# A change to a kernel

A Trainium2 kernel in raw Bass. Each change is traced through the code before it is run; then its result is given, and at the end why.

## The inputs

From the reference program:

~~~python
kernel_name = 'mk_seq_postln_d1_jaxref_r8_6d6125'
~~~

The reference program's inputs, by name, type and shape:

~~~text
L0_attn_x: float32 [16, 512, 128]
L0_attn_w_qkv: float32 [384, 128]
L0_attn_w_proj: float32 [128, 128]
L0_attn_q_norm_w: float32 [8]
L0_attn_k_norm_w: float32 [8]
L0_ffn_w_q: float32 [2048, 128]
L0_ffn_keys: float32 [8, 32, 2, 128]
L0_ffn_expert_down: float32 [1024, 128]
L0_ffn_expert_up: float32 [1024, 128]
L0_ffn_norm_w: float32 [128]
~~~

## The kernel

This version passes the check below. Parts that the changes do not touch are left out, as marked.

~~~python
import concourse.bass as bass
from concourse import mybir
from contextlib import ExitStack
from itertools import islice
class Signal:
    def __init__(self, sem, per_batch, seed=0):
        self.sem, self.per_batch, self.seed = sem, per_batch, seed
    def value(self, b, n):
        assert self.seed + n >= 1 or (isinstance(b, int) and b * self.per_batch + self.seed + n >= 1)
        return b * self.per_batch + (self.seed + n)
def attention_then_peer_layer(nc, x, w_qkv, w_proj, q_norm_w, k_norm_w, w_q, keys, expert_down, expert_up,
                              norm_w, rope_table, out):
    fp32, bf16, fp16, u16, i32 = (
        mybir.dt.float32, mybir.dt.bfloat16, mybir.dt.float16, mybir.dt.uint16, mybir.dt.int32)
    ALU, ACT, AX = mybir.AluOpType, mybir.ActivationFunctionType, mybir.AxisListType
    P = 128
    BATCH, T, D = x.shape
    NT = T // P
    NH, HD = 16, 8
    NPAIR = NH // 2
    SLOTS = 8
    SCALE = float(HD) ** -0.5
    H, NK, TOPK = keys.shape[0], keys.shape[1], 8
    NEXP = expert_down.shape[0]
    NHI = NEXP // P
    NCAND = 20
    SAFE_SCORE = 64.0
    LN_EPS, RMS_EPS = 1e-5, 1e-6
    NEG = -1e30
    KC_AT = [0, 512, 1024, 896]
    PCOLS = 1280
    UNITS = 5 * 2
    NG = NH // 4
    ctx = ExitStack()
    with ctx:
        def sb(name, shape, dt):
            return ctx.enter_context(nc.sbuf_tensor(name, shape, dt))
        def pb(name):
            return ctx.enter_context(nc.psum_tensor(name, [P, 512], fp32))
        def sem(name):
            return ctx.enter_context(nc.semaphore(name))
        ident = sb("ident", [P, P], fp32)
        ident_b = sb("ident_b", [P, P], bf16)
        causal = sb("causal", [P, P], bf16)
        cand_no = sb("cand_no", [P, NCAND, TOPK], u16)
        wqkvT = sb("wqkvT", [P, 3 * D], fp32)
        wprojT = sb("wprojT", [P, D], fp32)
        simW = sb("simW", [P, 2, H, NK], fp32)
        downT = sb("downT", [P, NEXP], fp32)
        up = sb("up", [P, NHI, D], fp32)
        normw = sb("normw", [P, 1], fp32)
        far = sb("far", [P, 1], i32)
        cosw = sb("cosw", [P, NT, 2, HD], fp32)
        sinw = sb("sinw", [P, NT, 2, HD], fp32)
        spare_out = sb("spare_out", [1, 2], fp32)
        xa = sb("xa", [P, NT, D], fp32)
        xr = sb("xr", [P, NT, D], fp32)
        xT = sb("xT", [P, T], fp32)
        qk_a = sb("qk_a", [P, 2, 2, NH, HD], fp32)
        qk_n = sb("qk_n", [P, 2, 2, NH, HD], fp32)
        qk_u = sb("qk_u", [P, 2, 2, NH, HD], fp32)
        AT_NORM2, AT_QK, AT_NORM1 = slice(0, NT), slice(NT, NT + 64), slice(NT + 64, NT + 64 + 2 * NT)
        qk_ms = sb("qk_ms", [P, 64 + 3 * NT], fp32)
        qk_rs = sb("qk_rs", [P, 64 + 3 * NT], fp32)
        qk_t = sb("qk_t", [P, 64 + 3 * NT], fp32)
        stack = sb("stack", [P, 2, 2, NH, SLOTS, HD], bf16)
        qT = sb("qT", [P, NPAIR, T], bf16)
        kT = [sb("kT_even", [P, NPAIR, T], bf16), sb("kT_odd", [P, NPAIR, T], bf16)]
        vp = sb("vp", [P, NT, NH, HD + 1], fp32)
        prob = sb("prob", [P, 4, PCOLS], fp32)
        xn = sb("xn", [P, T], fp32)
        rden = sb("rden", [P, NT, 4], fp32)
        r2 = sb("r2", [P, NT, D], fp32)
        o = r2[:, :, :].rearrange("p t (h d) -> p t h d", h=NH)
        r1 = xr
        stats = sb("stats", [P, NT, 6], fp32)
        mv = [sb("mv1", [P, NT, 2], fp32), sb("mv2", [P, NT, 2], fp32)]
        var, rs = (a[:, AT_NORM1].rearrange("p (i t) -> p i t", i=2) for a in (qk_ms, qk_rs))
        shift1 = sb("shift1", [P, NT], fp32)
        shift2 = sb("shift2", [P, NT], fp32)
        y_new = sb("y_new", [P, NT, D], fp32)
        y = sb("y", [P, NT, D], fp32)
        yi = sb("yi", [P, NT, D], fp32)
        oT = oTn = yi[:, :, :].rearrange("p t d -> p (t d)")
        sims = sb("sims", [P, 2, 2, H, NK], fp32)
        topv = sb("topv", [P, NT, 2, H, TOPK], fp32)
        topi = sb("topi", [P, NT, 2, H, TOPK], u16)
        i12 = sb("i12", [P, 2, H, TOPK], fp16)
        candv = sb("candv", [P, 2, H, NCAND], fp32)
        cande = sb("cande", [P, 2, H, NCAND], fp16)
        fsel = sb("fsel", [P, NT, H, TOPK], fp32)
        psel = sb("psel", [P, 2, H, TOPK], u16)
        gat = sb("gat", [P, 2, H, NCAND, TOPK], fp16)
        qk_r = gat[:, :, :, :, :].rearrange("p a h c k -> p (a h c k)").bitcast(fp32)[:, 0:512]\
            .rearrange("p (s t h d) -> p s t h d", s=2, t=2, h=NH)
        esel = sb("esel", [P, NT, H * TOPK], fp32)
        elo = esel[:, :, :].rearrange("p t k -> p (t k)").bitcast(u16).rearrange("p (a t c) -> p a t c", a=2, c=2)
        ehi = sb("ehi", [P, 2, P, 2], u16)
        wpart = sb("wpart", [P, 3, 2, P, 2], bf16)
        lo_no = sb("lo_no", [P, P], u16)
        hi_no = sb("hi_no", [P, 2 * NHI], u16)
# ... lines 102 to 124 left out
        S = [pb("S0"), pb("S1")]
        OV = pb("OV")
        A = pb("A")
        F = [pb("F0"), pb("F1")]
        G = [pb("G0"), pb("G1")]
        def stacked(bank):
            return bank[:, :].bitcast(bf16).rearrange("p (j t) -> p j t", j=NPAIR)
        w_loaded, const_done, zero_done = sem("w_loaded"), sem("const_done"), sem("zero_done")
        set_tr, set_ev, set_mm, set_w = sem("set_tr"), sem("set_ev"), sem("set_mm"), sem("set_w")
        waits_passed = sem("waits_passed")
        ROOT_STEPS = 11
        def signal(name, per_batch, seed=0):
            return Signal(sem(name), per_batch, seed)
# ... lines 138 to 154 left out
        qT_done = signal("qT_done", NT)
        kT_done = signal("kT_done", NT)
        s_ready = signal("s_ready", NG * UNITS)
        exp_done = signal("exp_done", NG * UNITS, 2)
        pv_done = signal("pv_done", NG, 1)
# ... lines 160 to 197 left out
        A_USES = [(f"o{g}", [(o_done, g + 1)]) for g in range(NG)]
        A_USES += [("oTn", [(oTn_done, 1)]), ("proj", [(ln1, 1)])]
        C_USES = [("xT", [(xT_done, 1)])]
        C_USES += [(f"qkv{t}", [(v_done, t + 1)]) for t in range(NT)]
        for t in range(NT):
            C_USES += [(f"Q{t}", [(qT_done, t + 1)]), (f"K{t}", [(kT_done, t + 1)])]
        F_USES = [("xn", [(xn_done, 1)])]
        F_USES += [(f"sims{t}", [(sims_done, t + 1)]) for t in range(NT)]
        F_USES += [("sel", [(dec, 2)])]
        F_USES += [(f"hid{c}", [(hid_done, c + 1)]) for c in range(NHI)]
        def pass_wait(eng):
            eng.sem_inc(waits_passed, 1)
        def number(uses, use):
            return [name for name, _ in uses].index(use)
        def wait_read(eng, b, uses, i):
            for s, n in uses[i][1]:
                eng.wait_ge(s.sem, s.value(b, n - s.per_batch if i < 0 else n))
        def a_filled(b, use):
            return a_ready.value(b, number(A_USES, use) + 1)
        def wait_a_empty(eng, b, use):
            wait_read(eng, b, A_USES, number(A_USES, use) - 1)
        def bank_c(use):
            return S[number(C_USES, use) % 2]
        def c_filled(b, use):
            return c_ready.value(b, number(C_USES, use) + 1)
        def wait_c_empty(eng, b, use):
            i = number(C_USES, use) - 2
            if i < 0:
                eng.wait_ge(exp_done.sem, exp_done.value(b, 0))
            else:
                wait_read(eng, b, C_USES, i)
        def bank_f(use):
            return F[number(F_USES, use) % 2]
        def f_filled(b, use):
            return f_ready.value(b, number(F_USES, use) + 1)
        def wait_f_empty(eng, b, use):
            wait_read(eng, b, F_USES, number(F_USES, use) - 2)
        SCORES = [[(0, 0, 0)], [(0, 1, 0), (0, 3, 384)], [(0, 2, 0), (1, 2, 256)],
                  [(1, 0, 0)], [(1, 1, 0), (1, 3, 384)]]
        SIMS_UNIT = 4
        SELECTION_STEP = 34
        WEIGHT_STEPS = list(range(1, 9)) + list(range(13, 29))
        block = ctx.enter_context(nc.Block())
        @block.sync
        def _(sp):
            loads = [
# ... lines 244 to 249 left out
                (normw[:, :], norm_w.rearrange("(p a) -> p a", a=1)),
                (qkw[:, 0, :], q_norm_w.rearrange("(a n) -> a n", a=1).to_broadcast([P, HD])),
                (qkw[:, 1, :], k_norm_w.rearrange("(a n) -> a n", a=1).to_broadcast([P, HD])),
                (rope[:, :, :, :], rope_table.rearrange("(t p) c d -> p t c d", p=P)),
            ]
            for dst, src in loads:
                sp.dma_start(dst, src).then_inc(w_loaded, 16)
            def load_xa(b):
                sp.dma_start(xa[:, :, :], x[b].rearrange("(t p) d -> p t d", p=P)).then_inc(xa_loaded.sem, 16)
            def load_xr(b):
                sp.dma_start(xr[:, :, :], x[b].rearrange("(t p) d -> p t d", p=P)).then_inc(xr_loaded.sem, 16)
            def store(b):
                sp.wait_ge(out_ready.sem, out_ready.value(b, 1))
                sp.dma_start(out[b].rearrange("(t p) d -> p t d", p=P), r2[:, :, :]).then_inc(out_stored.sem, 16)
            def next_xa(b):
                sp.wait_ge(c_ready.sem, c_filled(b, "xT"))
                load_xa(b + 1)
            def next_xr(b):
                sp.wait_ge(ln1.sem, ln1.value(b, ln1.per_batch))
                load_xr(b + 1)
# ... lines 270 to 285 left out
        def _(pool):
            pool.memset(ident[:, :], 0.0).then_inc(zero_done, 1)
            pool.memset(ident_b[:, :], 0.0).then_inc(zero_done, 1)
            pool.memset(causal[:, :], 0.0).then_inc(zero_done, 1)
            pool.wait_ge(zero_done, 3)
            for m in (ident, ident_b):
                pool.affine_select(out=m[:, :], in_=m[:, :], compare_op=ALU.not_equal, fill=1.0, base=0,
                                   pattern=[[-1, P]], channel_multiplier=1).then_inc(const_done, 1)
            pool.affine_select(out=causal[:, :], in_=causal[:, :], compare_op=ALU.is_ge, fill=NEG, base=0,
                               pattern=[[1, P]], channel_multiplier=-1).then_inc(const_done, 1)
            pool.iota(cand_no[:, :, :], pattern=[[1, NCAND], [0, TOPK]], base=0, channel_multiplier=0).then_inc(const_done, 1)
            pool.iota(lo_no[:, :], pattern=[[1, P]], base=0, channel_multiplier=0).then_inc(const_done, 1)
            for i in range(2):
                rows, own, other = slice(64 * i, 64 * i + 64), slice(NHI * i, NHI * i + NHI), slice(NHI - NHI * i, 2 * NHI - NHI * i)
                pool.wait_ge(const_done, 5 + 2 * i)
                pool.iota(hi_no[rows, own], pattern=[[P, NHI]], base=0, channel_multiplier=0).then_inc(const_done, 1)
                pool.wait_ge(const_done, 6 + 2 * i)
                pool.iota(hi_no[rows, other], pattern=[[0, NHI]], base=NEXP, channel_multiplier=0).then_inc(const_done, 1)
            pool.wait_ge(const_done, 9)
            def rotate(b, half):
                pool.wait_ge(qn_done.sem, qn_done.value(b, half + 1))
                pool.wait_ge(stack_done.sem, stack_done.value(b, half))
                for i in range(2):
                    for dst, tab in ((qk_a, cosw), (qk_u, sinw)):
                        w = tab[:, 2 * half + i].unsqueeze(2).to_broadcast([P, 2, NH, HD])
                        pool.tensor_tensor(dst[:, :, i], qk_n[:, :, i], w, ALU.mult).then_inc(rope_done.sem, 1)
                pool.wait_ge(rope_done.sem, rope_done.value(b, 4 * half + 4))
                a, u, r = (x[:, :, :, :, :].rearrange("p s t h d -> p (s t h) d") for x in (qk_a, qk_u, qk_r))
                pool.tensor_tensor(r[:, :, 0:4], a[:, :, 0:4], u[:, :, 4:8], ALU.subtract).then_inc(rot_done.sem, 1)
                pool.tensor_tensor(r[:, :, 4:8], a[:, :, 4:8], u[:, :, 0:4], ALU.add).then_inc(rot_done.sem, 1)
            def split(b, half):
                st = stack[:, :, :, :, :, :].rearrange("p s t h c d -> p (s t h) c d")
                u, r = (x[:, :, :, :, :].rearrange("p s t h d -> p (s t h) d") for x in (qk_u, qk_r))
                pool.wait_ge(first_done.sem, first_done.value(b, half + 1))
                pool.tensor_tensor(u, r, st[:, :, 2, :], ALU.subtract).then_inc(rest_done.sem, 1)
                pool.wait_ge(second_done.sem, second_done.value(b, half + 1))
                pool.tensor_tensor(st[:, 0:32, 4, :], u[:, 0:32], st[:, 0:32, 5, :], ALU.subtract)
                pool.tensor_tensor(st[:, 32:64, 0, :], u[:, 32:64], st[:, 32:64, 5, :], ALU.subtract)\
                    .then_inc(stack_done.sem, 1)
            def candidates(b, t):
# ... lines 326 to 333 left out
                for dst, one, two in ((candv, topv[:, t, 0], topv[:, t, 1]), (cande, i12[:, 0], i12[:, 1])):
                    c = dst[:, t % 2]
                    pool.tensor_tensor(c[:, :, 0:8], one[:, :, 0:1].to_broadcast([P, H, 8]), two, ALU.add)
                    pool.tensor_tensor(c[:, :, 8:12], one[:, :, 1:2].to_broadcast([P, H, 4]), two[:, :, 0:4],
                                       ALU.add)
                    pool.tensor_tensor(c[:, :, 12:16].rearrange("p h (a b) -> p h a b", a=2),
                                       one[:, :, 2:4].unsqueeze(3).to_broadcast([P, H, 2, 2]),
                                       two[:, :, 0:2].unsqueeze(2).to_broadcast([P, H, 2, 2]), ALU.add)
                    last = pool.tensor_tensor(c[:, :, 16:20], one[:, :, 4:8],
                                              two[:, :, 0:1].to_broadcast([P, H, 4]), ALU.add)
                last.then_inc(cand_done.sem, 1)
            def gather(b, t):
                pool.wait_ge(hotc_done.sem, hotc_done.value(b, t + 1))
                g = gat[:, t % 2]
                pool.tensor_tensor(g, g, cande[:, t % 2].unsqueeze(3).to_broadcast([P, H, NCAND, TOPK]), ALU.mult)\
                    .then_inc(gat_done.sem, 1)
                pool.wait_ge(gat_done.sem, gat_done.value(b, 2 * t + 1))
                pool.tensor_tensor(g[:, :, 0:10], g[:, :, 0:10], g[:, :, 10:20], ALU.add)\
                    .then_inc(gat_done.sem, 1)
            def keep_rows(b):
                pool.wait_ge(ln1.sem, ln1.value(b, ln1.per_batch))
                pool.wait_ge(ln2.sem, ln2.value(b, 1 - ln2.per_batch))
                pass_wait(pool)
                pool.tensor_copy(y[:, :, :], y_new[:, :, :]).then_inc(kept.sem, 1)
            def iteration(b, late, older, nxt):
# ... lines 359 to 367 left out
                if nxt is not None:
                    for half in range(2):
                        rotate(nxt, half)
                        split(nxt, half)
                if late is not None:
                    keep_rows(late)
# ... lines 374 to 382 left out
        def _(act):
            act.wait_ge(w_loaded, 160)
            spare_in = normw[0:1, 0:1]
            def normed(b):
                act.wait_ge(f_ready.sem, f_filled(b, "xn"))
                bank = bank_f("xn")
                act.activation(xn[:, :], bank[:, :], ACT.Copy, scale=normw[:, 0:1]).then_inc(xn_done.sem, 1)
            def similarities(b, t):
                act.wait_ge(f_ready.sem, f_filled(b, f"sims{t}"))
                act.wait_ge(top1_done.sem, top1_done.value(b, t - 1))
                bank = bank_f(f"sims{t}")
                act.activation(sims[:, t % 2].rearrange("p s h k -> p (s h k)"), bank[:, :], ACT.Copy)\
                    .then_inc(sims_done.sem, 1)
            def hidden(b, c):
                act.wait_ge(f_ready.sem, f_filled(b, f"hid{c}"))
                bank = bank_f(f"hid{c}")
                act.activation(hid[:, c, :], bank[:, :], ACT.Gelu).then_inc(hid_done.sem, 1)
            def taken_qkv(b, t):
                act.wait_ge(c_ready.sem, c_filled(b, f"qkv{t}"))
                bank = bank_c(f"qkv{t}")
                act.wait_ge(rot_done.sem, rot_done.value(b, t // 2 * 2))
                sides = bank[:, 0:2 * D].rearrange("p (s h d) -> p s h d", s=2, h=NH)
                act.activation(qk_a[:, :, t % 2], sides, ACT.Square)
                act.activation(qk_n[:, :, t % 2], sides, ACT.Copy).then_inc(sq_done.sem, 1)
                act.activation(vp[:, t, :, 0:HD], bank[:, 2 * D:3 * D].rearrange("p (h d) -> p h d", h=NH), ACT.Copy)\
                    .then_inc(v_done.sem, 1)
            def first_parts(b, half):
                st = stack[:, :, :, :, :, :].rearrange("p s t h c d -> p (s t h) c d")
                r = qk_r[:, :, :, :, :].rearrange("p s t h d -> p (s t h) d").unsqueeze(2)\
                    .to_broadcast([P, 64, 3, HD])
                act.wait_ge(rot_done.sem, rot_done.value(b, 2 * half + 2))
                act.activation(st[:, 0:32, 0:3, :], r[:, 0:32], ACT.Copy)
                act.activation(st[:, 32:64, 2:5, :], r[:, 32:64], ACT.Copy).then_inc(first_done.sem, 1)
            def second_parts(b, half):
                st = stack[:, :, :, :, :, :].rearrange("p s t h c d -> p (s t h) c d")
                u = qk_u[:, :, :, :, :].rearrange("p s t h d -> p (s t h) d").unsqueeze(2)\
                    .to_broadcast([P, 64, 2, HD])
                act.wait_ge(rest_done.sem, rest_done.value(b, half + 1))
                act.activation(st[:, 0:32, 3:6:2, :], u[:, 0:32], ACT.Copy)
                act.activation(st[:, 32:64, 1:6:4, :], u[:, 32:64], ACT.Copy).then_inc(second_done.sem, 1)
            def transposed(b, t):
                act.wait_ge(c_ready.sem, c_filled(b, f"Q{t}"))
                act.activation(qT[:, :, t * P:(t + 1) * P], stacked(bank_c(f"Q{t}")), ACT.Copy)\
                    .then_inc(qT_done.sem, 1)
                act.wait_ge(c_ready.sem, c_filled(b, f"K{t}"))
                src = stacked(bank_c(f"K{t}"))
                act.activation(kT[0][0:64, :, t * P:(t + 1) * P], src[0:64], ACT.Copy)
                act.activation(kT[1][64:128, :, t * P:(t + 1) * P], src[64:128], ACT.Copy).then_inc(kT_done.sem, 1)
            def exps(b, g, units):
                act.wait_ge(pv_done.sem, pv_done.value(b, g))
                for u in units:
                    n = g * UNITS + u
                    act.wait_ge(s_ready.sem, s_ready.value(b, n + 1))
                    h = 2 * (u // 5)
                    src = S[n % 2][:, :]
                    if u % 5 == 2:
                        dst = prob[:, h:h + 2, KC_AT[2]:KC_AT[2] + 256]
                        src = src.rearrange("p (h n) -> p h n", h=2)
                    else:
                        h, at = (h + u % 5 // 3, 0 if u % 5 in (0, 3) else 512)
                        dst = prob[:, h, at:at + 512]
                    act.activation(dst, src, ACT.Exp, scale=SCALE).then_inc(exp_done.sem, 1)
            def attended(b, g):
                act.wait_ge(pv_done.sem, pv_done.value(b, g + 1))
                if g:
                    act.wait_ge(a_ready.sem, a_filled(b, f"o{g - 1}"))
                act.activation(oT, OV[:, :], ACT.Copy).then_inc(oT_done.sem, 1)
            def norm1_rows(b):
                act.wait_ge(shift1_done.sem, shift1_done.value(b, 1))
                act.wait_ge(kept.sem, kept.value(b, 0))
                for t in range(NT):
                    last = act.activation(y_new[:, t, :], r1[:, t, :], ACT.Identity, scale=rs[:, 0, t:t + 1],
                                          bias=shift1[:, t:t + 1])
                last.then_inc(ln1.sem, 1)
            def norm2_rows(b):
                act.wait_ge(shift2_done.sem, shift2_done.value(b, 1))
                for t in range(NT):
                    last = act.activation(r2[:, t, :], r2[:, t, :], ACT.Identity, scale=qk_rs[:, t:t + 1],
                                          bias=shift2[:, t:t + 1])
                last.then_inc(out_ready.sem, 1)
            def iteration(b, late, older, oldest, nxt):
# ... lines 464 to 480 left out
                if nxt is not None:
                    act.wait_ge(c_ready.sem, c_filled(nxt, "xT"))
                    act.activation(xT[:, :], bank_c("xT")[:, :], ACT.Copy).then_inc(xT_done.sem, 1)
                    taken_qkv(nxt, 0)
                    taken_qkv(nxt, 1)
                if b is not None:
                    act.wait_ge(a_ready.sem, a_filled(b, "oTn"))
                    act.activation(oTn, A[:, :], ACT.Copy).then_inc(oTn_done.sem, 1)
                if late is not None:
                    act.activation(spare_out[:, 0:1], spare_in[:, :], ACT.Gelu)
# ... lines 491 to 528 left out
            norm2_rows(BATCH - 1)
        @block.tensor
        def _(pe):
            pe.wait_ge(w_loaded, 160)
            pe.wait_ge(const_done, 9)
            raw = ([wqkv_raw[:, g, :] for g in range(3)] + [wproj_raw] + [down_raw[:, g, :] for g in range(8)]
                   + [keys_raw[:, c, s, :] for s in range(2) for c in range(2)])
            for bank, quad in zip((S[0], S[1], OV, A), range(4)):
                for i in range(4):
                    last = nc.tensor.transpose(bank[:, i * P:(i + 1) * P], raw[4 * quad + i], ident[:, :])
                last.then_inc(set_tr, 1)
            pe.wait_ge(set_ev, 4)
            for s in range(2):
                for h in range(H):
                    col = (s * H + h) * NK
                    last = nc.tensor.matmul(G[0][:, col:col + NK], wq_raw[:, 2 * h + s, :],
                                            keysT[:, col:col + NK], start=True, stop=True)
            last.then_inc(set_mm, 1)
            pe.wait_ge(set_w, 1)
            pe.wait_ge(bound_steps, 5)
            far_scores = pe.value_load(far[0:1, 0:1], min_val=0, max_val=1)
            def transpose_x(b):
                pe.wait_ge(xa_loaded.sem, xa_loaded.value(b, 16))
                wait_c_empty(pe, b, "xT")
                for t in range(NT):
                    last = nc.tensor.transpose(bank_c("xT")[:, t * P:(t + 1) * P], xa[:, t, :], ident[:, :])
                last.then_inc(c_ready.sem, 1)
            def project_qkv(b, t):
                if t == 0:
                    pe.wait_ge(xT_done.sem, xT_done.value(b, 1))
                wait_c_empty(pe, b, f"qkv{t}")
                nc.tensor.matmul(bank_c(f"qkv{t}")[:, 0:3 * D], xT[:, t * P:(t + 1) * P], wqkvT[:, :], start=True, stop=True)\
                    .then_inc(c_ready.sem, 1)
            def transpose_stack(b, t):
                pe.wait_ge(stack_done.sem, stack_done.value(b, t // 2 + 1))
                for side, use in enumerate("QK"):
                    wait_c_empty(pe, b, f"{use}{t}")
                    st = stack[:, side, t % 2].rearrange("p (j h) s d -> p j (h s d)", h=2)
                    for j in range(NPAIR):
                        last = nc.tensor.transpose(stacked(bank_c(f"{use}{t}"))[:, j, :], st[:, j, :], ident_b[:, :])
                    last.then_inc(c_ready.sem, 1)
            def shift_by_maxima(b):
                pe.wait_ge(kT_done.sem, kT_done.value(b, NT))
                wait_a_empty(pe, b, "o0")
                for t in range(NT):
                    keys_up_to = (t + 1) * P
                    for h in range(NH):
                        n = t * NH + h
                        if n:
                            pe.wait_ge(peak_done.sem, peak_done.value(b, n))
                        nc.tensor.matmul(A[:, 0:keys_up_to], qT[:, h // 2, t * P:keys_up_to],
                                         kT[h % 2][:, h // 2, 0:keys_up_to], start=True, stop=False,
                                         skip_group_check=True)
                        nc.tensor.matmul(A[:, t * P:keys_up_to], causal[:, :], ident_b[:, :], start=False,
                                         stop=True, skip_group_check=True).then_inc(peak_ready.sem, 1)
                pe.wait_ge(peak_done.sem, peak_done.value(b, NT * NH))
                for t in range(NT):
                    pe.wait_ge(shift_steps.sem, shift_steps.value(b, 1 + 4 * (t + 1)))
                    if t:
                        pe.wait_ge(shift_added.sem, shift_added.value(b, t))
                    st = shift.rearrange("p (j h) c d -> p j (h c d)", h=2)
                    for j in range(NPAIR):
                        last = nc.tensor.transpose(stacked(A)[:, j, :], st[:, j, :], ident_b[:, :])
                    last.then_inc(shift_turned.sem, 1)
                pe.wait_ge(shift_added.sem, shift_added.value(b, NT))
            def scores(b, g, units):
                if g == 0:
                    pe.wait_ge(kT_done.sem, kT_done.value(b, NT))
                for u in units:
                    n = g * UNITS + u
                    pe.wait_ge(exp_done.sem, exp_done.value(b, n - 1))
                    j = 2 * g + u // 5
                    bank = S[n % 2]
                    for half, kc, col in SCORES[u % 5]:
                        pe_k = kT[half][:, j, kc * P:(kc + 1) * P]
                        nc.tensor.matmul(bank[:, col:col + T - kc * P], pe_k, qT[:, j, kc * P:T],
                                         start=True, stop=False, skip_group_check=True)
                        last = nc.tensor.matmul(bank[:, col:col + P], ident_b[:, :], causal[:, :],
                                                start=False, stop=True, skip_group_check=True)
                    last.then_inc(s_ready.sem, 1)
            def attend(b, g):
                pe.wait_ge(exp_done.sem, exp_done.value(b, (g + 1) * UNITS))
                pe.wait_ge(oT_done.sem, oT_done.value(b, g))
                if g == 0:
                    pe.wait_ge(ln2.sem, ln2.value(b, 1 - 3 * ln2.per_batch))
                for kc in range(NT):
                    for i in range(4):
                        last = nc.tensor.matmul(
                            OV[32 * i:32 * i + HD + 1, kc * P:T], vp[:, kc, 4 * g + i, :],
                            prob[:, i, KC_AT[kc]:KC_AT[kc] + T - kc * P], start=(kc == 0), stop=(kc == NT - 1),
                            skip_group_check=True)
                last.then_inc(pv_done.sem, 1)
            def transpose_o(b, g):
                pe.wait_ge(oT_done.sem, oT_done.value(b, g + 1))
                wait_a_empty(pe, b, f"o{g}")
                for t in range(NT):
                    last = nc.tensor.transpose(A[:, t * P:(t + 1) * P], oT[:, t * P:(t + 1) * P], ident[:, :])
                last.then_inc(a_ready.sem, 1)
            def turn_outputs(b):
                pe.wait_ge(o_done.sem, o_done.value(b, NG))
                wait_a_empty(pe, b, "oTn")
                for t in range(NT):
                    last = nc.tensor.transpose(A[:, t * P:(t + 1) * P],
                                               o[:, t].rearrange("p h d -> p (h d)"), ident[:, :])
                last.then_inc(a_ready.sem, 1)
            def project_out(b):
                pe.wait_ge(oTn_done.sem, oTn_done.value(b, 1))
                wait_a_empty(pe, b, "proj")
                for t in range(NT):
                    last = nc.tensor.matmul(A[:, t * P:(t + 1) * P], oTn[:, t * P:(t + 1) * P], wprojT[:, :],
                                            start=True, stop=True)
                last.then_inc(a_ready.sem, 1)
            def project_similarities(b, t):
                bank = bank_f(f"sims{t}")
                wait_f_empty(pe, b, f"sims{t}")
                pe.wait_ge(xn_done.sem, xn_done.value(b, 1))
                nc.tensor.matmul(bank[:, :], xn[:, t * P:(t + 1) * P],
                                 simW[:, :, :, :].rearrange("p s h k -> p (s h k)"), start=True, stop=True)\
                    .then_inc(f_ready.sem, 1)
            def transpose_yi(b):
                bank = bank_f("xn")
                pe.wait_ge(yi_done.sem, yi_done.value(b, 1))
                wait_f_empty(pe, b, "xn")
                for t in range(NT):
                    last = nc.tensor.transpose(bank[:, t * P:(t + 1) * P], yi[:, t, :], ident[:, :])
                last.then_inc(f_ready.sem, 1)
            def hidden_products(b):
                for c in range(NHI):
                    bank = bank_f(f"hid{c}")
                    wait_f_empty(pe, b, f"hid{c}")
                    nc.tensor.matmul(bank[:, :], downT[:, c * P:(c + 1) * P], xn[:, :], start=True, stop=True)\
                        .then_inc(f_ready.sem, 1)
            def transpose_selection(b):
                bank = bank_f("sel")
                pe.wait_ge(esel_done.sem, esel_done.value(b, NT))
                wait_f_empty(pe, b, "sel")
                for pair in range(2):
                    two = slice(2 * pair, 2 * pair + 2)
                    nc.tensor.transpose(bank[:, pair * P:(pair + 1) * P],
                                        esel[:, two, :].rearrange("p t k -> p (t k)"), ident[:, :])
                    last = nc.tensor.transpose(bank[:, (2 + pair) * P:(3 + pair) * P],
                                               fsel[:, two].rearrange("p t h k -> p (t h k)"), ident[:, :])
                last.then_inc(f_ready.sem, 1)
            def weights(b, part):
                chunk, quarter = part // 4, part % 4
                pair, bank = chunk // 4, G[chunk % 2]
                if part % 8 == 0:
                    pe.wait_ge(hot_done.sem, hot_done.value(b, part // 8 + 1))
                if quarter == 0:
                    pe.wait_ge(g_free.sem, g_free.value(b, chunk - 1))
                for i in range(8 * quarter, 8 * quarter + 8):
                    t = chunk % 4 * 32 + i
                    for w_part in range(3):
                        last = nc.tensor.matmul(bank[:, 16 * i:16 * i + 16], onehot[:, pair, t, :],
                                                whot[:, t, w_part, :],
                                                start=(w_part == 0), stop=(w_part == 2))
                if quarter == 3:
                    last.then_inc(g_ready.sem, 1)
            def expert_outputs(b):
                pe.wait_ge(g_free.sem, g_free.value(b, 8))
                batches = min(3, BATCH - b) if isinstance(b, int) else 3
                pe.wait_ge(oT_done.sem, oT_done.value(b, NG * batches))
                for t in range(NT):
                    for c in range(NHI):
                        last = nc.tensor.matmul(OV[:, t * P:(t + 1) * P], hid[:, c, t * P:(t + 1) * P],
                                                up[:, c, :], start=(c == 0), stop=(c == NHI - 1))
                last.then_inc(ffn_ready.sem, 1)
# ... lines 696 to 737 left out
                    transpose_stack(nxt, 2)
                if late is not None:
                    for part in range(0, 4):
                        weights(late, part)
                if nxt is not None:
                    transpose_stack(nxt, 3)
                if late is not None:
                    for part in range(4, 8):
                        weights(late, part)
                if nxt is not None and shifted:
                    shift_by_maxima(nxt)
            def layer(shifted):
                iteration(None, None, None, 0, shifted)
                iteration(0, None, None, 1, shifted)
                iteration(1, 0, None, 2, shifted)
                with nc.Fori(2, BATCH - 1, engines=bass.OrderedEngineSet([pe.engine]), hint_back_edge=True) as b:
                    iteration(b, b - 1, b - 2, b + 1, shifted)
                iteration(BATCH - 1, BATCH - 2, BATCH - 3, None, shifted)
                iteration(None, BATCH - 1, BATCH - 2, None, shifted)
                iteration(None, None, BATCH - 1, None, shifted)
            with pe.If(far_scores == 0):
                layer(False)
            with pe.If(far_scores != 0):
                layer(True)
        @block.vector
        def _(dve):
            for s in seeded:
                dve.sem_inc(s.sem, s.seed)
            spare = (SLOTS - 2) * HD
            rows = stack[:, :, :, :, :, :].rearrange("p s t h c d -> p s (t h) (c d)")
            dve.memset(rows[:, 0, :, spare:], 0.0)
            dve.memset(rows[:, 1, :, spare + 3:], 0.0)
            dve.memset(rows[:, 1, :, spare:spare + 3], 1.0)
            dve.memset(kT[0][64:128, :, :], 0.0)
            dve.memset(kT[1][0:64, :, :], 0.0)
            dve.memset(vp[:, :, :, HD:HD + 1], 1.0)
            dve.wait_ge(w_loaded, 160)
            for tab, k in ((cosw, 0), (sinw, 1)):
                for s in range(2):
                    for half in range(2):
                        dve.scalar_tensor_tensor(
                            tab[:, :, s, 4 * half:4 * half + 4], rope[:, :, k, :], float(HD) ** 0.5,
                            qkw[:, s, 4 * half:4 * half + 4].unsqueeze(1).to_broadcast([P, NT, 4]),
                            ALU.mult, ALU.mult)
            dve.tensor_tensor(qkw_sq, qkw, qkw, ALU.mult).then_inc(bound_steps, 1)
            dve.wait_ge(bound_steps, 1)
            dve.tensor_tensor(pair_sq, qkw_sq[:, :, 0:4], qkw_sq[:, :, 4:8], ALU.max).then_inc(bound_steps, 1)
            dve.wait_ge(bound_steps, 2)
            dve.tensor_tensor(score_sq, pair_sq[:, 0, :], pair_sq[:, 1, :], ALU.mult).then_inc(bound_steps, 1)
            dve.wait_ge(bound_steps, 3)
            dve.tensor_reduce(most_sq, score_sq, AX.X, ALU.max).then_inc(bound_steps, 1)
            dve.wait_ge(bound_steps, 4)
            dve.tensor_scalar(far[:, :], most_sq, (SAFE_SCORE / (SCALE * HD)) ** 2, None, ALU.is_gt)\
                .then_inc(bound_steps, 1)
            dve.wait_ge(bound_steps, 5)
            far_scores = dve.value_load(far[0:1, 0:1], min_val=0, max_val=1)
            dve.wait_ge(set_tr, 4)
            dve.tensor_copy(wqkvT[:, :], S[0][:, 0:3 * P])
            dve.tensor_copy(wprojT[:, :], S[0][:, 3 * P:4 * P]).then_inc(set_ev, 1)
            dve.tensor_copy(downT[:, 0:512], S[1][:, :]).then_inc(set_ev, 1)
            dve.tensor_copy(downT[:, 512:1024], OV[:, :]).then_inc(set_ev, 1)
            dve.tensor_copy(keysT, A[:, :]).then_inc(set_ev, 1)
            dve.wait_ge(set_mm, 1)
            dve.tensor_copy(simW[:, :, :, :].rearrange("p s h k -> p (s h k)"), G[0][:, :]).then_inc(set_w, 1)
            def inverse_root(x, y, t, steps, b, n, beside=()):
                los = iter(beside)
                def step(instruction):
                    instruction.then_inc(steps.sem, 1)
                    for lo in islice(los, 1):
                        one_hot(lo)
# ... lines 808 to 818 left out
                dve.wait_ge(steps.sem, steps.value(b, n + ROOT_STEPS))
            def squares_summed(b, half):
                groups = qk_a[:, :, :, :, :].rearrange("p s t h d -> p (s t h) d")
                dve.wait_ge(sq_done.sem, sq_done.value(b, 2 * half + 2))
                dve.tensor_reduce(qk_ms[:, AT_QK], groups, AX.X, ALU.add).then_inc(ms_done.sem, 1)
                dve.wait_ge(ms_done.sem, ms_done.value(b, half + 1))
                dve.tensor_scalar(qk_ms[:, AT_QK], qk_ms[:, AT_QK], HD * RMS_EPS, None, ALU.add)\
                    .then_inc(qroot.sem, 1)
            def roots(b, half, cols, beside):
                n = half * (1 + ROOT_STEPS)
                dve.wait_ge(qroot.sem, qroot.value(b, n + 1))
                inverse_root(qk_ms[:, cols], qk_rs[:, cols], qk_t[:, cols], qroot, b, n + 1, beside)
            def normalise(b, half):
                groups = qk_n[:, :, :, :, :].rearrange("p s t h d -> p (s t h) d")
                dve.tensor_tensor(groups, groups, qk_rs[:, AT_QK].unsqueeze(2).to_broadcast([P, 64, HD]),
                                  ALU.mult).then_inc(qn_done.sem, 1)
            def shift_by_maxima(b):
# ... lines 836 to 843 left out
                for t in range(NT):
# ... lines 845 to 857 left out
                    dve.wait_ge(shift_turned.sem, shift_turned.value(b, t + 1))
                    qt = qT[:, :, t * P:(t + 1) * P]
                    dve.tensor_tensor(qt, qt, stacked(A), ALU.add).then_inc(shift_added.sem, 1)
            def normalise_o(b, g):
                if g == 0:
                    dve.wait_ge(out_stored.sem, out_stored.value(b, -32))
                dve.wait_ge(a_ready.sem, a_filled(b, f"o{g}"))
                heads = A[:, :].rearrange("p (t h c) -> p t h c", t=NT, h=4)
                dve.reciprocal(rden[:, :, :], heads[:, :, :, HD]).then_inc(rden_done.sem, 1)
                dve.wait_ge(rden_done.sem, rden_done.value(b, g + 1))
                dve.tensor_tensor(o[:, :, 4 * g:4 * g + 4, :], heads[:, :, :, 0:HD],
                                  rden[:, :, :].unsqueeze(3).to_broadcast([P, NT, 4, HD]), ALU.mult)\
                    .then_inc(o_done.sem, 1)
            def moments(src, i, steps, b):
                dve.wait_ge(steps.sem, steps.value(b, 1))
                for t in range(NT):
                    last = dve.bn_stats(stats[:, t, :], src[:, t, :])
                last.then_inc(steps.sem, 1)
                dve.wait_ge(steps.sem, steps.value(b, 2))
                pass_wait(dve)
                for t in range(NT):
                    last = dve.bn_aggr(mv[i][:, t, :], stats[:, t, :])
                last.then_inc(steps.sem, 1)
                dve.wait_ge(steps.sem, steps.value(b, 3))
            def norm1_moments(b):
                dve.wait_ge(a_ready.sem, a_filled(b, "proj"))
                dve.wait_ge(xr_loaded.sem, xr_loaded.value(b, 16))
                dve.tensor_tensor(r1[:, :, :].rearrange("p t d -> p (t d)"), A[:, :],
                                  xr[:, :, :].rearrange("p t d -> p (t d)"), ALU.add).then_inc(ln1.sem, 1)
                moments(r1, 0, ln1, b)
                dve.tensor_scalar(var[:, 0, :], mv[0][:, :, 1], LN_EPS, None, ALU.add)
                dve.tensor_scalar(var[:, 1, :], mv[0][:, :, 1], 1.0 + RMS_EPS, RMS_EPS * LN_EPS,
                                  ALU.mult, ALU.add).then_inc(ln1.sem, 1)
                dve.wait_ge(ln1.sem, ln1.value(b, 4))
            def norm1_root(b):
                inverse_root(qk_ms[:, AT_NORM1], qk_rs[:, AT_NORM1], qk_t[:, AT_NORM1], root_alone,
                             b - (BATCH - 1), 0)
            def norm1(b):
                for t in range(NT):
                    last = dve.tensor_scalar(yi[:, t, :], r1[:, t, :], mv[0][:, t, 0:1], rs[:, 1, t:t + 1],
                                             ALU.subtract, ALU.mult)
                last.then_inc(yi_done.sem, 1)
                dve.scalar_tensor_tensor(shift1[:, :], mv[0][:, :, 0], -1.0, rs[:, 0, :], ALU.mult, ALU.mult)\
                    .then_inc(shift1_done.sem, 1)
            def norm2(b):
                dve.wait_ge(ffn_ready.sem, ffn_ready.value(b, 1))
                dve.wait_ge(out_stored.sem, out_stored.value(b, 0))
                dve.wait_ge(kept.sem, kept.value(b, 1))
                dve.tensor_tensor(r2[:, :, :].rearrange("p t d -> p (t d)"), OV[:, :],
                                  y[:, :, :].rearrange("p t d -> p (t d)"), ALU.add).then_inc(ln2.sem, 1)
                moments(r2, 1, ln2, b)
                dve.tensor_scalar(qk_ms[:, AT_NORM2], mv[1][:, :, 1], LN_EPS, None, ALU.add)\
                    .then_inc(ln2.sem, 1)
            def norm2_shift(b):
                dve.scalar_tensor_tensor(shift2[:, :], mv[1][:, :, 0], -1.0, qk_rs[:, AT_NORM2], ALU.mult, ALU.mult)\
                    .then_inc(shift2_done.sem, 1)
            def norm2_root(b):
                dve.wait_ge(ln2.sem, ln2.value(b, 4))
                inverse_root(qk_ms[:, AT_NORM2], qk_rs[:, AT_NORM2], qk_t[:, AT_NORM2], root_alone,
                             b - (BATCH - 3) + 1, 0)
# ... lines 918 to 930 left out
            def top_pairs(b, t):
# ... lines 932 to 944 left out
                dims = [P, H, NCAND, TOPK]
                dve.tensor_tensor(gat[:, t % 2], psel[:, t % 2].unsqueeze(2).to_broadcast(dims),
                                  cand_no[:, :, :].unsqueeze(1).to_broadcast(dims), ALU.is_equal)\
                    .then_inc(hotc_done.sem, 1)
            def selected(b, t):
                dve.wait_ge(gat_done.sem, gat_done.value(b, 2 * t + 2))
                dve.tensor_reduce(esel[:, t, :].rearrange("p (h k) -> p h k", h=H),
                                  gat[:, t % 2, :, 0:10, :].rearrange("p h c k -> p h k c"), AX.X, ALU.add).then_inc(esel_done.sem, 1)
            def decode(b):
                bank = bank_f("sel")
                n = 2 * P
                twice = lambda a: a.unsqueeze(2).to_broadcast([P, n, 2])
                pairs = lambda a: a.rearrange("p a t c -> p (a t) c")
                flat = lambda a: a.rearrange("p a t c -> p (a t c)")
                e, w = bank[:, 0:n], bank[:, n:2 * n]
                w0, w1, w2 = (pairs(wpart[:, i]) for i in range(3))
                rest = wrest[:, :, :].rearrange("p a t -> p (a t)")
# ... lines 962 to 973 left out
            def one_hot(n):
                pair, t = n // 16, n % 16 * 8
                dims = [P, 8, P // 2, 2]
                lo = lo_no[:, :].rearrange("p (c i) -> p c i", i=2).unsqueeze(1).to_broadcast(dims)
                e = elo[:, pair, t:t + 8, :].unsqueeze(2).to_broadcast(dims)
                dve.tensor_tensor(onehot[:, pair, t:t + 8, :].rearrange("p t (c i) -> p t c i", i=2), lo, e,
                                  ALU.is_equal)
            def one_hots(ns):
                for n in ns:
                    one_hot(n)
            def weighted_one_hots(b, quarter):
                pair, t0 = quarter // 2, quarter % 2 * 64
                dims = [P, 64, NHI, 2]
                if quarter == 0:
                    dve.wait_ge(dec.sem, dec.value(b, 4))
                else:
                    dve.wait_ge(hot_done.sem, hot_done.value(b, quarter))
                hi = hi_no[:, :].rearrange("p (c i) -> p c i", i=2).unsqueeze(1).to_broadcast(dims)
                hot = hot_hi[:, :, :].rearrange("p t (c i) -> p t c i", i=2)
                dve.tensor_tensor(hot, hi, ehi[:, pair, t0:t0 + 64].unsqueeze(2).to_broadcast(dims),
                                  ALU.is_equal).then_inc(hi_done.sem, 1)
                dve.wait_ge(hi_done.sem, hi_done.value(b, quarter + 1))
                if quarter >= 2:
                    dve.wait_ge(g_ready.sem, g_ready.value(b, 2 * quarter - 2))
                for part in range(3):
                    last = dve.tensor_tensor(whot[:, t0:t0 + 64, part, :].rearrange("p t (c i) -> p t c i", i=2), hot,
                                             wpart[:, part, pair, t0:t0 + 64].unsqueeze(2).to_broadcast(dims),
                                             ALU.mult)
                last.then_inc(hot_done.sem, 1)
            def apply_weights(b, chunk):
                if chunk == 0:
                    dve.wait_ge(hid_done.sem, hid_done.value(b, NHI))
                dve.wait_ge(g_ready.sem, g_ready.value(b, chunk + 1))
                pair, t0 = chunk // 4, chunk % 4 * 32
                h = hid[:, :, :].rearrange("p c (a s t) -> p a s c t", a=2, s=2)[:, pair, :, :, t0:t0 + 32]
                g = G[chunk % 2][:, :].rearrange("p (t s c) -> p s c t", s=2, c=NHI)
                dve.tensor_tensor(h, g, h, ALU.mult).then_inc(g_free.sem, 1)
# ... lines 1011 to 1098 left out
            def layer(shifted):
                iteration(None, None, None, None, 0, shifted)
                iteration(0, None, None, None, 1, shifted)
                iteration(1, 0, None, None, 2, shifted)
                iteration(2, 1, 0, None, 3, shifted)
                with nc.Fori(3, BATCH - 1, engines=bass.OrderedEngineSet([dve.engine]), hint_back_edge=True) as b:
                    iteration(b, b - 1, b - 2, b - 3, b + 1, shifted)
                iteration(BATCH - 1, BATCH - 2, BATCH - 3, BATCH - 4, None, shifted)
                iteration(None, BATCH - 1, BATCH - 2, BATCH - 3, None, shifted)
                iteration(None, None, BATCH - 1, BATCH - 2, None, shifted)
# ... lines 1109 to 1112 left out
_INS = ["L0_attn_x", "L0_attn_w_qkv", "L0_attn_w_proj", "L0_attn_q_norm_w", "L0_attn_k_norm_w", "L0_ffn_w_q",
        "L0_ffn_keys", "L0_ffn_expert_down", "L0_ffn_expert_up", "L0_ffn_norm_w"]
def rope_constants(seq_len, head_dim, theta):
    import numpy as np
    freqs = theta ** (-np.arange(0, head_dim, 2, dtype=np.float32) / head_dim)
    ang = np.arange(seq_len, dtype=np.float32)[:, None] * freqs.astype(np.float32)[None, :]
    return np.stack([np.cos(ang), np.sin(ang)], axis=1).astype(np.float32)
def kernel(**inputs):
# ... lines 1121 to 1127 left out
    args = [nc.dram_tensor(n, a.shape, mybir.dt.from_np(a.dtype), kind="ExternalInput").ap()
            for n, a in arrays.items()]
    out = nc.dram_tensor("out", inputs["L0_attn_x"].shape, mybir.dt.float32, kind="ExternalOutput").ap()
# ... lines 1131 to 1133 left out
~~~

## The check

Each version is built for the chip and then run in the instruction-level simulator with its race detector on. The run must end, and the outputs must be finite and agree with the reference within bounds. A version can fail by a data race, a semaphore race, a deadlock, NaN or inf, wrong values, a read of memory that it has not written, or a refusal by the build. The simulator fills memory that was never written with NaN and refuses most reads of bytes that still belong to an earlier tile.

## Change 1, to the kernel above

~~~diff
--- before.py
+++ after.py
@@ -599,13 +599,18 @@
                     pe.wait_ge(exp_done.sem, exp_done.value(b, n - 1))
                     j = 2 * g + u // 5
                     bank = S[n % 2]
-                    for half, kc, col in SCORES[u % 5]:
+                    blocks = SCORES[u % 5]
+                    for half, kc, col in blocks:
                         pe_k = kT[half][:, j, kc * P:(kc + 1) * P]
                         nc.tensor.matmul(bank[:, col:col + T - kc * P], pe_k, qT[:, j, kc * P:T],
-                                         start=True, stop=False, skip_group_check=True)
-                        last = nc.tensor.matmul(bank[:, col:col + P], ident_b[:, :], causal[:, :],
-                                                start=False, stop=True, skip_group_check=True)
-                    last.then_inc(s_ready.sem, 1)
+                                         start=(col == 0), stop=False, skip_group_check=True)
+                    if len(blocks) == 2:
+                        diagonal = bank[:, :].rearrange("p (c n) -> p c n", n=P)[:, 0:NT:blocks[1][2] // P]
+                        mask = causal[:, :].unsqueeze(1).to_broadcast([P, 2, P])
+                    else:
+                        diagonal, mask = bank[:, 0:P], causal[:, :]
+                    nc.tensor.matmul(diagonal, ident_b[:, :], mask, start=False, stop=True, skip_group_check=True)\
+                        .then_inc(s_ready.sem, 1)
             def attend(b, g):
                 pe.wait_ge(exp_done.sem, exp_done.value(b, (g + 1) * UNITS))
                 pe.wait_ge(oT_done.sem, oT_done.value(b, g))
~~~

### Trace

1. The diff has one hunk, in `scores` on TensorE.
- `blocks = SCORES[u % 5]` names the same list.
- The score matmul changes from `start=True` to `start=(col == 0)`. It writes `bank = S[n % 2]`.
- The per-block mask matmul leaves the loop, and one mask matmul per unit follows it.
- For two blocks the output is `bank` viewed as `p c n` with slice `0:NT:blocks[1][2] // P`, and the moving operand is `causal` broadcast to `[P, 2, P]`.
- For one block the operands are `bank[:, 0:P]` and `causal[:, :]`.
- `s_ready` is incremented on the mask matmul. No wait is added or removed.

2. Sizes. `transpose_x` fills a 512-column bank with `NT` blocks of `P`, and `xT` is copied from the whole bank, so T = 512 and NT = 4. With `UNITS = 10` and `NG = 4`, `s_ready` has 40 increments per batch. The loop still gives one increment per unit, so `act.wait_ge(s_ready.sem, s_ready.value(b, n + 1))` in `exps` meets the same counts: n = 0 needs 1 and n = 39 needs 40.

3. Columns per unit, with width `T - kc * P`:
- u%5 = 0: (0,0,0) writes 0:512. The diagonal is 0:128.
- u%5 = 1: (0,1,0) writes 0:384 and (0,3,384) writes 384:512. The step is 384//128 = 3, so `0:4:3` picks c = 0 and 3, columns 0:128 and 384:512.
- u%5 = 2: (0,2,0) writes 0:256 and (1,2,256) writes 256:512. The step is 2, so `0:4:2` picks c = 0 and 2, columns 0:128 and 256:384.
- u%5 = 3: (1,0,0), as unit 0.
- u%5 = 4: as unit 1 with half 1.
The old code masked `col:col + P` for each block: 0:128 with 384:512, and 0:128 with 256:384. The new slices select exactly those columns, and both have count 2, which matches the mask's middle dimension. Units 5 to 9 repeat the pattern with j = 2g + 1. The last unit, g = 3 and u = 9, has n = 39, bank S[1], j = 7 < NPAIR = 8.

4. Does the second block, now without `start`, add onto stale scores? The Trainium skill, page "PSUM — Partial Sum Buffer", states that a first matmul clears the written-bits of the whole 2 KiB bank on the quadrants it writes, and that a later matmul without the flag overwrites where the bit is clear and adds where it is set. It names this idiom as valid when the groups use disjoint columns.
- Take unit n = 1 in S[1]. The first matmul has col 0 and `start=True`. Its stationary operand `pe_k` is 128×128, so it writes all four quadrants. All bits of S[1] clear, then 0:384 are set.
- The second matmul has `start=False` and writes 384:512, where the bits are clear. It overwrites and sets them.
- Unit n = 2 in S[0] behaves alike: 0:256, then 256:512.
- Each `S` is `[P, 512]` fp32, exactly one bank, so the clear reaches the second block's columns.
Every list in `SCORES` has col 0 first, so each unit opens with the clearing matmul.

5. Does the merged mask add rather than overwrite? After the loop in unit 1, the bits are set on 0:384 by the first matmul and on 384:512 by the second. No `start=True` lies between those writes and the mask matmul. Had the second block kept `start=True`, it would have cleared the bits of 0:128, and the late mask would have replaced those scores. The line `start=(col == 0)` prevents that. The mask with `start=False` therefore adds on both diagonals. The product `ident_b.T @ mask` gives `causal` in each of the two 128-column groups, the same addend the old code gave each block.

6. Can another matmul clear the bank in the middle of a unit? The other TensorE users of `S` in `iteration`, which are `transpose_x`, `project_qkv` and `transpose_stack`, are issued by other functions. A unit's two or three matmuls are issued consecutively inside one trip of `for u in units`. The Trainium skill, page "TensorE: Matmul & The Clock Gate", states that matmuls start and end in program order and only weight loads are pulled ahead. So the mask lands after both score blocks, and its `s_ready` increment fires after all three writes. The TensorE `iteration` is partly left out, and the diff does not alter its calls.

7. Ordering against ScalarE. `pe.wait_ge(exp_done.sem, exp_done.value(b, n - 1))` stays ahead of the first matmul of each unit. With seed 2 the value is 40b + 2 + n − 1. For n = 5 that is 40b + 6, which is four exps of this batch done, units 0 to 3. Unit 3 was the last reader of S[1], the bank unit 5 writes. For n = 39 it needs 38 exps done, through unit 37 in S[1]. The set of bytes written per unit is unchanged, so this wait covers the new writes in the same way. In the other direction `exps` reads `S[n % 2][:, :]` only after `s_ready` reaches n + 1. All 512 columns were written in that unit, so no stale or unwritten column is read.

8. Legality of the new operands.
- The output is in PSUM, fp32, with pattern partitions × [step 384 or 256, count 2] × [1, 128]. That is 256 elements within one bank, under the 512 limit. The furthest element is 384 + 127 = 511. The later steps are below one row, so no step leaves the partition row. The PSUM page notes that a strided output sets bits only on the columns it addresses, so strided outputs do execute.
- The moving operand is `causal`, bf16 in SBUF, pattern partitions × [0, 2] × [1, 128]. That is 256 elements, shape `[P, 2, P]`, equal to the output's shape. Both matmul inputs are bf16.
- On a step of 0 in a moving operand, the Trainium skill does not say. This point is not settled by the printed lines and remains a risk of refusal by the build.
- `skip_group_check=True` is on all three matmuls, so the group check is waived on each.

9. First write of the inputs. `causal` and `ident_b` are zeroed by `memset`, waited by `zero_done` ≥ 3, and filled by `affine_select` with `const_done` increments. TensorE passes `pe.wait_ge(const_done, 9)` before any matmul. `kT` and `qT` reads are unchanged behind the `kT_done` wait. No tensor or semaphore is added, so space is the same.

10. Weighing. Counts, waits and written columns are unchanged by steps 2, 3 and 7. The riskiest new access is the second block's write without `start`, followed by the late mask add. It is closed by `start=(col == 0)` on a first matmul that spans all four quadrants of a whole-bank tensor. What remains is a possible refusal of the three-dimensional strided output or the zero-step moving operand, which no printed line makes certain. The forecast is a pass.

Verdict before the run: it passes the check (chance of passing: 80 in 100).

### Result

The version passed the check. It also gave the right result on a Trainium2 chip.

## Why change 1 passed

A near version failed with a data race:

~~~text
PsumBankConflict: PSUM bank conflict (core 0): PE WRITE(S0) and the earlier PE WRITE(S0) both use PSUM bank 0, partitions 0-31, and nothing orders them: the earlier instruction is PE instruction #111 and engine PE is only synchronized with PE instructions through #106. PSUM collision: two Tensor Engine matmuls from different row tiles (stationary operands at SBUF partitions 0 and 64, tiling mode 64x128) write the same PSUM bank quadrant (partitions 0-127 and 0-127) without ordering. The PE array runs different row tiles of one tiling mode concurrently; on trn2 this is NRT error 1004 (PSUM_COLLISION) at 4 or more fp32 columns per matmul and silently wrong sums at 1-2 columns.
[cut]
~~~

From that version to this one (the hunks that bear on the fault; one other is left out):

~~~diff
--- before.py
+++ after.py
@@ -66,5 +66,5 @@
         stack = sb("stack", [P, 2, 2, NH, SLOTS, HD], bf16)
         qT = sb("qT", [P, NPAIR, T], bf16)
-        kT = sb("kT", [P, NPAIR, T], bf16)
+        kT = [sb("kT_even", [P, NPAIR, T], bf16), sb("kT_odd", [P, NPAIR, T], bf16)]
         vp = sb("vp", [P, NT, NH, HD + 1], fp32)
         prob = sb("prob", [P, 4, PCOLS], fp32)
@@ -427,5 +427,6 @@
                 act.wait_ge(c_ready.sem, c_filled(b, f"K{t}"))
                 src = stacked(bank_c(f"K{t}"))
-                act.activation(kT[:, :, t * P:(t + 1) * P], src, ACT.Copy).then_inc(kT_done.sem, 1)
+                act.activation(kT[0][0:64, :, t * P:(t + 1) * P], src[0:64], ACT.Copy)
+                act.activation(kT[1][64:128, :, t * P:(t + 1) * P], src[64:128], ACT.Copy).then_inc(kT_done.sem, 1)
             def exps(b, g, units):
                 act.wait_ge(pv_done.sem, pv_done.value(b, g))
@@ -600,11 +600,16 @@
                     j = 2 * g + u // 5
                     bank = S[n % 2]
-                    for half, kc, col in SCORES[u % 5]:
-                        rows = slice(64 * half, 64 * half + 64)
-                        nc.tensor.matmul(bank[:, col:col + T - kc * P], kT[rows, j, kc * P:(kc + 1) * P], qT[rows, j, kc * P:T],
-                                         start=True, stop=False, skip_group_check=True)
-                        last = nc.tensor.matmul(bank[:, col:col + P], ident_b[:, :], causal[:, :],
-                                                start=False, stop=True, skip_group_check=True)
-                    last.then_inc(s_ready.sem, 1)
+                    blocks = SCORES[u % 5]
+                    for half, kc, col in blocks:
+                        pe_k = kT[half][:, j, kc * P:(kc + 1) * P]
+                        nc.tensor.matmul(bank[:, col:col + T - kc * P], pe_k, qT[:, j, kc * P:T],
+                                         start=(col == 0), stop=False, skip_group_check=True)
+                    if len(blocks) == 2:
+                        diagonal = bank[:, :].rearrange("p (c n) -> p c n", n=P)[:, 0:NT:blocks[1][2] // P]
+                        mask = causal[:, :].unsqueeze(1).to_broadcast([P, 2, P])
+                    else:
+                        diagonal, mask = bank[:, 0:P], causal[:, :]
+                    nc.tensor.matmul(diagonal, ident_b[:, :], mask, start=False, stop=True, skip_group_check=True)\
+                        .then_inc(s_ready.sem, 1)
             def attend(b, g):
                 pe.wait_ge(exp_done.sem, exp_done.value(b, (g + 1) * UNITS))
@@ -769,4 +774,6 @@
             dve.memset(rows[:, 1, :, spare + 3:], 0.0)
             dve.memset(rows[:, 1, :, spare:spare + 3], 1.0)
+            dve.memset(kT[0][64:128, :, :], 0.0)
+            dve.memset(kT[1][0:64, :, :], 0.0)
             dve.memset(vp[:, :, :, HD:HD + 1], 1.0)
             dve.wait_ge(w_loaded, 160)
~~~

Change 1 adds one weak point: two score blocks now stand back to back in one bank, with no mask matmul between them. The near version's fault is a different one: it kept a mask matmul after each block, and the lines that remove its fault were already in the kernel before change 1, which keeps them.

First, `start=(col == 0)` lets only the first block clear the written-bits of `S[n % 2]`. The second block overwrites its disjoint columns (384:512 or 256:512), and the merged mask adds on both diagonals. The Trainium skill, page "PSUM — Partial Sum Buffer", gives this rule. Keeping `start=True` on the second block would replace the scores in 0:128 with the mask (not run).

Second, `pe_k = kT[half][:, j, kc * P:(kc + 1) * P]` and `qT[:, j, kc * P:T]` span all 128 partitions. So every score matmul uses the full array. The unused halves of `kT` are zeroed by `dve.memset(kT[0][64:128, :, :], 0.0)` and its twin, so the extra rows add nothing to the scores.

The near version sliced `kT[rows, ...]` with `rows = slice(64 * half, 64 * half + 64)`. Its message names two writes to `S0` from row tiles at partitions 0 and 64. The pair is likely the blocks of `[(0, 2, 0), (1, 2, 256)]`, the only entry that mixes halves; its first use is n = 2, bank `S[0]`. The message and the same page agree: different row tiles of one tiling mode may not write one bank quadrant at once, and queue order does not separate them.

The trace in hindsight. The forecast was right. Steps 4 and 5 decided it: one clearing matmul per unit, disjoint columns, then the mask add. Step 6 closed on program order, which gives no protection across row tiles of one tiling mode; the trace never raised that collision. It is closed by the 128×128 `pe_k` that step 4 noted for another purpose. The doubt of step 8 is settled: the build accepted the zero-step moving operand and the strided output, and the chip gave the right result. Step 6 rested on the left-out `iteration`, and step 7 on the `Signal` seeds being applied through `seeded`, whose definition is left out.

To carry over. When matmuls of several blocks are regrouped in one PSUM bank and a later matmul adds onto all of them, check that on each quadrant only the first clears the bank and that blocks on the same quadrant use disjoint columns. Check also that matmuls of one tiling mode that write the same quadrant of that bank use the same row tile or are ordered by a wait or an explicit drain, since program order does not separate different row tiles of one tiling mode.
